# First full version of the gated Mamba and top-2 expert block: a hand-synchronised, stage-pipelined kernel over five engines

A Trainium2 kernel in raw Bass, reviewed for correctness before it was run.

## The reference

~~~python
import numpy as np
import jax
import jax.numpy as jnp
def _softmax(x, axis=-1):
    return jax.nn.softmax(x, axis=axis)
def _gelu(x):
    return jax.nn.gelu(x, approximate=True)
def _silu(x):
    return jax.nn.silu(x)
def _sigmoid(x):
    return jax.nn.sigmoid(x)
def _layernorm(x, axis=-1, eps=1e-05):
    m = jnp.mean(x, axis=axis, keepdims=True)
    v = jnp.var(x, axis=axis, keepdims=True)
    return (x - m) / jnp.sqrt(v + eps)
def _scatter_add(tgt, idx, src, axis=0):
    return tgt.at[idx].add(src)
def _segment_sum(src, seg, n):
    return jax.ops.segment_sum(src, seg, n)
kernel_name = 'mk_flamingo_gated_d1_seqx_r4_3d3011'
def setup_inputs(seed: int=0):
    np.random.seed(seed)
    _w = jnp.asarray
    def _rec_inputs():
        import jax
        import jax.numpy as jnp
        _rk = jax.random.key(seed)
        x = 4.136e-05 + 0.9999 * jax.random.normal(jax.random.fold_in(_rk, 1), (4, 512, 512), jnp.float32)
        _lenS = 512 - jax.random.randint(jax.random.fold_in(_rk, 7), (4,), 0, max(1, 512 // 4) + 1, jnp.int32)
        _lenS2 = 512 - jax.random.randint(jax.random.fold_in(_rk, 8), (4,), 0, max(1, 512 // 4) + 1, jnp.int32)
        _ctx_1024P = jax.random.normal(jax.random.fold_in(_rk, 11), (4, 16, 256), jnp.float32)
        _ctx_1024c = jax.random.dirichlet(jax.random.fold_in(_rk, 511), 0.3 * jnp.ones((16,), jnp.float32), (4, 512))
        _ctx_1024t = jnp.einsum('bsk,bkd->bsd', _ctx_1024c, _ctx_1024P)
        _ctx_1024t = _ctx_1024t * jax.lax.rsqrt(jnp.mean(jnp.square(_ctx_1024t)) + 1e-12) * 0.953939
        ctx_1024 = -0.000292821 + 1.00034 * (_ctx_1024t + 0.3 * jax.random.normal(jax.random.fold_in(_rk, 611), (4, 512, 256), jnp.float32))
        _g = jax.random.normal(jax.random.fold_in(_rk, 9001), (2, 1), jnp.float32)
        _g = jnp.sign(_g) * jnp.maximum(jnp.abs(_g), 1.0) + (_g == 0) * 1.0
        g_xattn = _g[0]
        g_ffn = _g[1]
        return (x, ctx_1024, g_xattn, g_ffn)
    x, ctx_1024, g_xattn, g_ffn = _rec_inputs()
    def _L0_xattn_setup():
        import jax, jax.numpy as jnp
        import numpy as np
        import math
        B, L, DM = (2, 512, 256)
        DS, DC, EXP = (16, 4, 2)
        DI = EXP * DM
        DR = math.ceil(DM / 16)
        DT_MIN, DT_MAX, DT_FLOOR = (0.001, 0.1, 0.0001)
        def _ssm_forward(hidden_states, z, in_proj_w, conv_w, conv_b, x_proj_w, dt_proj_w, dt_proj_b, A_log, D):
            b = hidden_states.shape[0]
            x = jnp.einsum('ed,bld->bel', in_proj_w, hidden_states)
            xp = jnp.pad(x, ((0, 0), (0, 0), (DC - 1, 0)))
            xc = jax.lax.conv_general_dilated(xp, conv_w[:, None, :], window_strides=(1,), padding='VALID', dimension_numbers=('NCH', 'OIH', 'NCH'), feature_group_count=DI)
            u = jax.nn.silu(xc + conv_b[None, :, None])
            x_dbl = jnp.einsum('ke,bel->bkl', x_proj_w, u)
            dt_lo = x_dbl[:, :DR]
            Bm = x_dbl[:, DR:DR + DS]
            Cm = x_dbl[:, DR + DS:]
            delta = jax.nn.softplus(jnp.einsum('er,brl->bel', dt_proj_w, dt_lo) + dt_proj_b[None, :, None])
            A = -jnp.exp(A_log)
            def step(state, xs):
                d_t, B_t, C_t, u_t = xs
                dA = jnp.exp(d_t[..., None] * A)
                state = state * dA + (d_t * u_t)[..., None] * B_t[:, None, :]
                y_t = jnp.einsum('ben,bn->be', state, C_t)
                return (state, y_t)
            xs = (jnp.moveaxis(delta, -1, 0), jnp.moveaxis(Bm, -1, 0), jnp.moveaxis(Cm, -1, 0), jnp.moveaxis(u, -1, 0))
            state0 = jnp.zeros((b, DI, DS), delta.dtype)
            _, ys = jax.lax.scan(step, state0, xs)
            y = jnp.moveaxis(ys, 0, -1)
            y = y + D[None, :, None] * u
            y = y * jax.nn.silu(z)
            return jnp.swapaxes(y, 1, 2)
        key = jax.random.key(seed)
        ks = jax.random.split(key, 8)
        hidden_states = jax.random.normal(ks[0], (B, L, DM), jnp.float32)
        z = jax.random.normal(ks[1], (B, DI, L), jnp.float32)
        in_proj_w = jax.random.normal(ks[2], (DI, DM), jnp.float32) * DM ** (-0.5)
        conv_w = jax.random.normal(ks[3], (DI, DC), jnp.float32) * DC ** (-0.5)
        conv_b = jnp.zeros((DI,), jnp.float32)
        x_proj_w = jax.random.normal(ks[4], (DR + 2 * DS, DI), jnp.float32) * DI ** (-0.5)
        dt_std = DR ** (-0.5)
        dt_proj_w = jax.random.uniform(ks[5], (DI, DR), jnp.float32, -dt_std, dt_std)
        dt = jnp.exp(jax.random.uniform(ks[6], (DI,), jnp.float32) * (math.log(DT_MAX) - math.log(DT_MIN)) + math.log(DT_MIN))
        dt = jnp.clip(dt, DT_FLOOR)
        dt_proj_b = dt + jnp.log(-jnp.expm1(-dt))
        A_log = jnp.log(jnp.broadcast_to(jnp.arange(1, DS + 1, dtype=jnp.float32), (DI, DS)))
        D = jnp.ones((DI,), jnp.float32)
        return dict(hidden_states=hidden_states, z=z, in_proj_w=in_proj_w, conv_w=conv_w, conv_b=conv_b, x_proj_w=x_proj_w, dt_proj_w=dt_proj_w, dt_proj_b=dt_proj_b, A_log=A_log, D=D)
    _L0_xattn_all = _L0_xattn_setup()
    _L0_xattn_in = {k: v for k, v in _L0_xattn_all.items() if k in ('in_proj_w', 'conv_w', 'conv_b', 'x_proj_w', 'dt_proj_w', 'dt_proj_b', 'A_log', 'D')}
    del _L0_xattn_all
    def _L0_ffn_setup():
        import jax, jax.numpy as jnp
        import numpy as np
        TOPK = 2
        key = jax.random.key(seed)
        ks = jax.random.split(key, 6)
        B, T, H, S, r, ad = (2, 1024, 512, 32, 16, 32)
        h = jax.random.normal(ks[0], (B, T, H), dtype=jnp.float32)
        Wr = jax.random.normal(ks[1], (S, H), dtype=jnp.float32) * 0.02
        U = jax.random.normal(ks[2], (S, H, r), dtype=jnp.float32) * 0.02
        V = jax.random.normal(ks[3], (S, r, H), dtype=jnp.float32) * 0.02
        attr = jax.random.normal(ks[4], (S, ad), dtype=jnp.float32) * 0.02
        Wa = jax.random.normal(ks[5], (1, ad), dtype=jnp.float32) * 0.02
        return {'h': h, 'Wr': Wr, 'U': U, 'V': V, 'attr': attr, 'Wa': Wa}
    _L0_ffn_all = _L0_ffn_setup()
    _L0_ffn_in = {k: v for k, v in _L0_ffn_all.items() if k in ('Wr', 'U', 'V', 'attr', 'Wa')}
    del _L0_ffn_all
    return {'x': x, 'ctx_1024': ctx_1024, 'g_xattn': g_xattn, 'g_ffn': g_ffn, 'L0_xattn_in_proj_w': _L0_xattn_in['in_proj_w'], 'L0_xattn_conv_w': _L0_xattn_in['conv_w'], 'L0_xattn_conv_b': _L0_xattn_in['conv_b'], 'L0_xattn_x_proj_w': _L0_xattn_in['x_proj_w'], 'L0_xattn_dt_proj_w': _L0_xattn_in['dt_proj_w'], 'L0_xattn_dt_proj_b': _L0_xattn_in['dt_proj_b'], 'L0_xattn_A_log': _L0_xattn_in['A_log'], 'L0_xattn_D': _L0_xattn_in['D'], 'L0_ffn_Wr': _L0_ffn_in['Wr'], 'L0_ffn_U': _L0_ffn_in['U'], 'L0_ffn_V': _L0_ffn_in['V'], 'L0_ffn_attr': _L0_ffn_in['attr'], 'L0_ffn_Wa': _L0_ffn_in['Wa']}
def reference(x, ctx_1024, g_xattn, g_ffn, L0_xattn_in_proj_w, L0_xattn_conv_w, L0_xattn_conv_b, L0_xattn_x_proj_w, L0_xattn_dt_proj_w, L0_xattn_dt_proj_b, L0_xattn_A_log, L0_xattn_D, L0_ffn_Wr, L0_ffn_U, L0_ffn_V, L0_ffn_attr, L0_ffn_Wa):
    import jax
    import jax.numpy as jnp
    def _L0_xattn_ref(hidden_states, z, in_proj_w, conv_w, conv_b, x_proj_w, dt_proj_w, dt_proj_b, A_log, D):
        import jax, jax.numpy as jnp
        import numpy as np
        import math
        B, L, DM = (2, 512, 256)
        DS, DC, EXP = (16, 4, 2)
        DI = EXP * DM
        DR = math.ceil(DM / 16)
        DT_MIN, DT_MAX, DT_FLOOR = (0.001, 0.1, 0.0001)
        def _ssm_forward(hidden_states, z, in_proj_w, conv_w, conv_b, x_proj_w, dt_proj_w, dt_proj_b, A_log, D):
            b = hidden_states.shape[0]
            x = jnp.einsum('ed,bld->bel', in_proj_w, hidden_states)
            xp = jnp.pad(x, ((0, 0), (0, 0), (DC - 1, 0)))
            xc = jax.lax.conv_general_dilated(xp, conv_w[:, None, :], window_strides=(1,), padding='VALID', dimension_numbers=('NCH', 'OIH', 'NCH'), feature_group_count=DI)
            u = jax.nn.silu(xc + conv_b[None, :, None])
            x_dbl = jnp.einsum('ke,bel->bkl', x_proj_w, u)
            dt_lo = x_dbl[:, :DR]
            Bm = x_dbl[:, DR:DR + DS]
            Cm = x_dbl[:, DR + DS:]
            delta = jax.nn.softplus(jnp.einsum('er,brl->bel', dt_proj_w, dt_lo) + dt_proj_b[None, :, None])
            A = -jnp.exp(A_log)
            def step(state, xs):
                d_t, B_t, C_t, u_t = xs
                dA = jnp.exp(d_t[..., None] * A)
                state = state * dA + (d_t * u_t)[..., None] * B_t[:, None, :]
                y_t = jnp.einsum('ben,bn->be', state, C_t)
                return (state, y_t)
            xs = (jnp.moveaxis(delta, -1, 0), jnp.moveaxis(Bm, -1, 0), jnp.moveaxis(Cm, -1, 0), jnp.moveaxis(u, -1, 0))
            state0 = jnp.zeros((b, DI, DS), delta.dtype)
            _, ys = jax.lax.scan(step, state0, xs)
            y = jnp.moveaxis(ys, 0, -1)
            y = y + D[None, :, None] * u
            y = y * jax.nn.silu(z)
            return jnp.swapaxes(y, 1, 2)
        return _ssm_forward(hidden_states, z, in_proj_w, conv_w, conv_b, x_proj_w, dt_proj_w, dt_proj_b, A_log, D)
    def _L0_ffn_ref(h, Wr, U, V, attr, Wa):
        import jax, jax.numpy as jnp
        import numpy as np
        TOPK = 2
        S = Wr.shape[0]
        sc = jnp.einsum('bth,sh->bts', h, Wr)
        _, idx = jax.lax.top_k(sc, TOPK)
        m = jax.nn.one_hot(idx, S, dtype=sc.dtype).sum(axis=-2)
        g = jax.nn.softmax(sc, axis=-1) * m
        g = g / (g.sum(axis=-1, keepdims=True) + 1e-08)
        hU = jnp.einsum('bth,shr->btsr', h, U)
        out = jnp.einsum('bts,btsr,srh->bth', g, hU, V)
        aw = jax.nn.sigmoid(attr @ Wa[0])
        gate = (g @ aw)[..., None]
        return out * (0.9 + 0.2 * gate)
    x = x + jnp.tanh(g_xattn[0]) * _L0_xattn_ref(ctx_1024, _layernorm(x, axis=-1), L0_xattn_in_proj_w, L0_xattn_conv_w, L0_xattn_conv_b, L0_xattn_x_proj_w, L0_xattn_dt_proj_w, L0_xattn_dt_proj_b, L0_xattn_A_log, L0_xattn_D)
    x = x + jnp.tanh(g_ffn[0]) * _L0_ffn_ref(_layernorm(x, axis=-1), L0_ffn_Wr, L0_ffn_U, L0_ffn_V, L0_ffn_attr, L0_ffn_Wa)
    return x
_drawn_inputs = setup_inputs
def setup_inputs(seed=0):
    import zlib
    import numpy as np
    out = dict(_drawn_inputs(seed))
    spreads = {'L0_xattn_conv_b': (0.0, 0.277), 'L0_xattn_D': (1.0, 0.2)}
    factors = {'L0_xattn_dt_proj_w': 6.489,
     'L0_xattn_dt_proj_b': 2.91,
     'L0_ffn_attr': 8.0,
     'L0_ffn_Wa': 8.0}
    for name, (base, spread) in spreads.items():
        noise = np.random.default_rng([zlib.crc32(name.encode()), seed]).standard_normal(out[name].shape)
        drawn = base * np.exp(spread * noise) if base else spread * noise
        out[name] = jnp.asarray(drawn.astype(out[name].dtype))
    for name, factor in factors.items():
        out[name] = (out[name] * factor).astype(out[name].dtype)
    return out
~~~

## The kernel

A first version; none has passed the check yet.

The kernel computes both residual branches in one raw Bass program. It software-pipelines four batches over seven stages, so that the input projection, the selective-scan preparation, the scan itself and the routed FFN of four different batches overlap. Each engine runs its own four-trip loop per stage. Counting semaphores start at `START = 16`, so that waits on earlier trips need no special case. The scan runs channel-major, its states are turned on the tensor engine, and y is accumulated token-major, so the FFN can consume it directly.

~~~python
from contextlib import ExitStack
import concourse.bass as bass
from concourse import mybir
ALU = mybir.AluOpType
ACT = mybir.ActivationFunctionType
F32 = mybir.dt.float32
I32 = mybir.dt.int32
U32 = mybir.dt.uint32
P = 128
Q = 4
EPS = 1e-5
GATE_EPS = 1e-8
START = 16
def flamingo(nc, x, ctx_t, g_xattn, g_ffn, in_w_t, conv_w, conv_b, x_w_t, dt_w_t, dt_b, a_log, d_skip,
             router_t, u_w, v_w, attr_t, attr_w, out):
    B, L, E = x.shape
    DM = ctx_t.shape[1]
    KD = DM // P
    DR = dt_w_t.shape[0]
    NS = a_log.shape[1]
    S = router_t.shape[1]
    R = u_w.shape[1] // S
    AD = attr_t.shape[0]
    TAPS = conv_w.shape[1]
    BROW = 32
    NB = NS // Q
    assert L == E == Q * P and NB == 4 and S * R == Q * P and TAPS == 4
    STAGES = range(-2, B + 1)
    def project_in(st):
        return 0 <= st + 2 < B
    def prepare_in(st):
        return 0 <= st + 1 < B
    def scan_in(st):
        return 0 <= st < B
    def ffn_in(st):
        return 0 <= st - 1 < B
    def turn_kinds(st):
        return ["h"] * ffn_in(st) + ["du"] * prepare_in(st) + ["hug"] * ffn_in(st) + ["z"] * scan_in(st)
    def turns_before(st):
        return sum(prepare_in(s) + Q * len(turn_kinds(s)) for s in STAGES if s < st)
    def turn(st, j, kind):
        if kind == "c":
            return turns_before(st)
        return turns_before(st) + 1 * prepare_in(st) + turn_kinds(st).index(kind) + len(turn_kinds(st)) * j
    with ExitStack() as ctx:
        def sb(name, shape, dt=F32):
            return ctx.enter_context(nc.sbuf_tensor(name, shape, dt))
        def psum(name, shape):
            return ctx.enter_context(nc.psum_tensor(name, shape, F32))
        def sem(name):
            return ctx.enter_context(nc.semaphore(name))
        ident = sb("ident", [P, P])
        iota_i = sb("iota_i", [P, S], I32)
        iota_f = sb("iota_f", [P, S])
        eps_c = sb("eps_c", [P, 1])
        minus_half = sb("minus_half", [P, 1])
        a_neg = sb("a_neg", [P, Q, NS])
        cw = sb("cw", [P, Q, TAPS])
        cb = sb("cb", [P, Q])
        dsk = sb("dsk", [P, Q])
        w_small = sb("w_small", [P, Q, BROW + NS])
        w_c = sb("w_c", [P, Q, NS])
        w_in = sb("w_in", [P, KD, P])
        w_dt = sb("w_dt", [DR + 1, P])
        router = sb("router", [P, Q, S])
        u_sb = sb("u_sb", [P, Q, S * R])
        v_sb = sb("v_sb", [P, Q, E])
        at_sb = sb("at_sb", [AD, S])
        wa_sb = sb("wa_sb", [AD, 1])
        wa_wide = sb("wa_wide", [AD, P])
        aw = sb("aw", [P, S])
        gx = sb("gx", [P, 1])
        gf = sb("gf", [P, 1])
        xs = sb("xs", [P, 3, Q, L])
        cx = sb("cx", [P, 2, KD, L])
        v = sb("v", [P, L])
        th = sb("th", [P, L])
        u = sb("u", [P, Q, L])
        xd = sb("xd", [DR + 1, L])
        xb = sb("xb", [BROW + NS, L])
        c_t = sb("c_t", [P, 2, Q, NS])
        sp = sb("sp", [P, L])
        delta = sb("delta", [P, 2, Q, L])
        du = sb("du", [P, 2, Q, L])
        dut = sb("dut", [P, L])
        zst = sb("zst", [P, 6])
        zmv = sb("zmv", [P, 2])
        zr = sb("zr", [P, 4])
        zh = sb("zh", [P, L])
        zt = sb("zt", [P, L])
        sz_t = sb("sz_t", [P, 2, Q, E])
        bbc = sb("bbc", [P, 4, L])
        dbu = sb("dbu", [P, 2, Q, L])
        state = sb("state", [P, 2, Q, L])
        acc = sb("acc", [P, 3, Q, E])
        fm = sb("fm", [P, E])
        x2 = sb("x2", [P, E])
        fst = sb("fst", [P, 6])
        fmv = sb("fmv", [P, 2])
        fr = sb("fr", [P, 3])
        h = sb("h", [P, E])
        h_t = sb("h_t", [P, Q, P])
        sc = sb("sc", [P, S])
        top = sb("top", [P, 8])
        top_i = sb("top_i", [P, 8], U32)
        top_f = sb("top_f", [P, 2])
        nmx = sb("nmx", [P, 1])
        ex = sb("ex", [P, S])
        z_sum = sb("z_sum", [P, 1])
        e1 = sb("e1", [P, S])
        e2 = sb("e2", [P, S])
        em = sb("em", [P, S])
        ga = sb("ga", [P, 8])
        gsc = sb("gsc", [P, S])
        gw = sb("gw", [P, S])
        hug = sb("hug", [P, S, R])
        hug_t = sb("hug_t", [P, Q, P])
        ot = sb("ot", [P, E])
        b_rows = nc.dram_tensor("b_rows", [B * NS, L], F32).ap()
        p_da = psum("p_da", [P, 2, L])
        p_st = psum("p_st", [P, 2, E])
        p_in = psum("p_in", [P, L])
        p_dl = psum("p_dl", [P, L])
        p_tr = psum("p_tr", [P, Q, P])
        p_f = psum("p_f", [P, E])
        s_w = sem("weights_loaded")
        s_x = [sem(f"x_loaded{i}") for i in range(3)]
        s_cx = [sem(f"ctx_loaded{i}") for i in range(2)]
        s_win = sem("w_in_loaded")
        s_wdt = sem("w_dt_loaded")
        s_bst = sem("b_stored")
        s_bbc = [sem(f"b_broadcast{i}") for i in range(4)]
        s_out = sem("out_stored")
        po_c = sem("pool_constants")
        ve_c = sem("dve_constants")
        stood = sem("stood")
        ac_c = sem("act_constants")
        pe_c = sem("pe_constants")
        pe_in = sem("pe_in_projected")
        pe_xd = sem("pe_small_projected")
        pe_dl = sem("pe_dt_projected")
        pe_turn = sem("pe_turned")
        pe_st = sem("pe_states_turned")
        pe_sc = sem("pe_scores")
        pe_hu = sem("pe_hu")
        pe_v = sem("pe_v")
        ac_v = sem("act_conv_started")
        ac_th = sem("act_tanh_v")
        ac_xd = sem("act_small_copied")
        ac_sp = sem("act_softplus")
        ac_du = sem("act_d_u")
        ac_z = sem("act_z")
        ac_turn = sem("act_turn_copied")
        ac_da = sem("act_decay")
        ac_h = sem("act_h")
        ac_sc = sem("act_scores_copied")
        ac_e = sem("act_exp_scores")
        ve_tap = sem("dve_taps")
        ve_u = sem("dve_u")
        ve_dl = sem("dve_delta")
        ve_zs = sem("dve_z_statistics")
        ve_z = sem("dve_z")
        ve_scan = sem("dve_scanned")
        ve_acc = sem("dve_accumulated")
        ve_f = sem("dve_residual_statistics")
        ve_top = sem("dve_top")
        ve_g = sem("dve_gates")
        ve_hug = sem("dve_gated")
        ve_out = sem("dve_out")
        po_dbu = sem("pool_dbu")
        po_du = sem("pool_du")
        po_f = sem("pool_f_scale")
        po_z = sem("pool_z_scale")
        N_W = 14
        block = ctx.enter_context(nc.Block())
        def started(eng, sems):
            for s in sems:
                eng.sem_inc(s, START)
        @block.sync
        def _(eng):
            def load_x(b):
                eng.dma_start(xs[:, b % 3], x[b].rearrange("(c p) l -> p c l", p=P)).then_inc(s_x[b % 3], 16)
            def load_ctx(b):
                eng.dma_start(cx[:, b % 2], ctx_t[b].rearrange("(k p) l -> p k l", p=P)).then_inc(s_cx[b % 2], 16)
            load_ctx(0)
            eng.dma_start(cw[:, :, :], conv_w.rearrange("(c p) k -> p c k", p=P)).then_inc(s_w, 16)
            eng.dma_start(w_c[:, :, :], x_w_t.rearrange("(c p) k -> p c k", p=P)[:, :, DR + NS:]).then_inc(s_w, 16)
            eng.dma_start(a_neg[:, :, :], a_log.rearrange("(c p) n -> p c n", p=P)).then_inc(s_w, 16)
            eng.dma_start(router[:, :, :], router_t.rearrange("(c p) s -> p c s", p=P)).then_inc(s_w, 16)
            eng.dma_start(at_sb[:, :], attr_t).then_inc(s_w, 16)
            with nc.allow_non_contiguous_dma(reason="one number for each channel"):
                eng.dma_start(cb[:, :], conv_b.rearrange("(c p) -> p c", p=P)).then_inc(s_w, 16)
                eng.dma_start(dsk[:, :], d_skip.rearrange("(c p) -> p c", p=P)).then_inc(s_w, 16)
                eng.dma_start(wa_sb[:, :], attr_w.rearrange("a k -> k a")).then_inc(s_w, 16)
                eng.dma_start(gx[:, :], g_xattn.partition_broadcast(P)).then_inc(s_w, 16)
                eng.dma_start(gf[:, :], g_ffn.partition_broadcast(P)).then_inc(s_w, 16)
            eng.wait_ge(po_c, 1)
            eng.dma_start(w_small[:, :, 0:DR], x_w_t.rearrange("(c p) k -> p c k", p=P)[:, :, 0:DR]).then_inc(s_w, 16)
            eng.dma_start(w_small[:, :, BROW:BROW + NS],
                          x_w_t.rearrange("(c p) k -> p c k", p=P)[:, :, DR:DR + NS]).then_inc(s_w, 16)
            load_x(0)
            load_ctx(1)
            eng.dma_start(u_sb[:, :, :], u_w.rearrange("(c p) n -> p c n", p=P)).then_inc(s_w, 16)
            eng.dma_start(v_sb[:, :, :], v_w.rearrange("(c p) n -> p c n", p=P)).then_inc(s_w, 16)
            load_x(1)
            load_x(2)
            in_blocks = in_w_t.rearrange("(k p) e -> p k e", p=P)
            dt_bias = dt_b.rearrange("(a e) -> a e", a=1)
            for st in STAGES:
                if prepare_in(st):
                    b = st + 1
                    eng.wait_ge(ac_xd, START + 2 * b + 2)
                    eng.dma_start(b_rows[b * NS:(b + 1) * NS, :], xb[BROW:BROW + NS, :]).then_inc(s_bst, 16)
                if project_in(st) and st + 2 >= 2:
                    eng.wait_ge(pe_in, START + Q * (st + 1))
                    load_ctx(st + 2)
                if 3 <= st + 1 < B:
                    eng.wait_ge(ve_f, START + 4 * Q * (st - 1))
                    load_x(st + 1)
                if scan_in(st):
                    eng.wait_ge(s_bst, 16 * (st + 1))
                if not (prepare_in(st) or project_in(st) or scan_in(st)):
                    continue
                with eng.Fori(0, Q) as j:
                    if project_in(st):
                        q = j + Q * (st + 2)
                        eng.wait_ge(pe_in, q + START)
                        eng.dma_start(w_in[:, :, :], in_blocks[:, :, bass.ds(j * P, P)]).then_inc(s_win, 16)
                    if prepare_in(st):
                        q = j + Q * (st + 1)
                        eng.wait_ge(pe_dl, q + START)
                        eng.dma_start(w_dt[0:DR, :], dt_w_t[:, bass.ds(j * P, P)]).then_inc(s_wdt, 16)
                        eng.dma_start(w_dt[DR:DR + 1, :], dt_bias[:, bass.ds(j * P, P)]).then_inc(s_wdt, 16)
                    if scan_in(st):
                        for i in range(NB):
                            n = j * NB + NS * st + i
                            eng.wait_ge(po_dbu, n - 3 + START)
                            row = b_rows[bass.ds(n, 1), :].rearrange("a l -> (a l)")
                            eng.dma_start(bbc[:, i, :], row.partition_broadcast(P)).then_inc(s_bbc[i], 16)
        @block.gpsimd
        def _(eng):
            started(eng, [po_dbu, po_du, po_f, po_z])
            eng.memset(w_small[:, :, :], 0.0).then_inc(po_c, 1)
            eng.memset(ident[:, :], 0.0).then_inc(po_c, 1)
            eng.memset(xd[:, :], 1.0).then_inc(po_c, 1)
            eng.memset(eps_c[:, :], EPS).then_inc(po_c, 1)
            eng.memset(minus_half[:, :], -0.5).then_inc(po_c, 1)
            eng.iota(iota_i[:, :], [[1, S]], base=0, channel_multiplier=0).then_inc(po_c, 1)
            eng.wait_ge(po_c, 6)
            eng.affine_select(out=ident[:, :], in_=ident[:, :], compare_op=ALU.not_equal, fill=1.0, base=0,
                              pattern=[[-1, P]], channel_multiplier=1).then_inc(po_c, 1)
            def times_b(st, j, i):
                b, n = st, j * NB + NS * st + i
                eng.wait_ge(s_bbc[i], (j + (Q * b + 1)) * 16)
                eng.wait_ge(ve_scan, (n - 1) * Q + START)
                eng.tensor_tensor(dbu[:, i % 2, :, :], du[:, b % 2, :, :],
                                  bbc[:, i:i + 1, :].to_broadcast([P, Q, L]), ALU.mult).then_inc(po_dbu, 1)
            def scale_of_f(st, j):
                f = j + Q * (st - 1)
                eng.wait_ge(ve_f, f * 4 + (START + 4))
                eng.wait_ge(ac_h, f + START)
                eng.tensor_tensor(fr[:, 0:1], fmv[:, 1:2], eps_c[:, :], ALU.add).then_inc(po_f, 1)
                eng.wait_ge(po_f, f * 3 + (START + 1))
                eng.tensor_tensor(fr[:, 1:2], fr[:, 0:1], minus_half[:, :], ALU.pow).then_inc(po_f, 1)
                eng.wait_ge(po_f, f * 3 + (START + 2))
                eng.sem_inc(stood, 1)
                eng.tensor_scalar(fr[:, 2:3], fmv[:, 0:1], fr[:, 1:2], -1.0, ALU.mult, ALU.mult).then_inc(po_f, 1)
            def scale_of_z(st, j):
                q = j + Q * st
                eng.wait_ge(ve_zs, q * 2 + (START + 2))
                eng.wait_ge(ac_z, q * 2 + START)
                eng.tensor_tensor(zr[:, 0:1], zmv[:, 1:2], eps_c[:, :], ALU.add).then_inc(po_z, 1)
                eng.wait_ge(po_z, q * 4 + (START + 1))
                eng.tensor_tensor(zr[:, 1:2], zr[:, 0:1], minus_half[:, :], ALU.pow).then_inc(po_z, 1)
                eng.wait_ge(po_z, q * 4 + (START + 2))
                eng.sem_inc(stood, 1)
                eng.tensor_scalar(zr[:, 2:3], zr[:, 1:2], 0.5, None, ALU.mult).then_inc(po_z, 1)
                eng.wait_ge(po_z, q * 4 + (START + 3))
                eng.sem_inc(stood, 1)
                eng.tensor_scalar(zr[:, 3:4], zmv[:, 0:1], zr[:, 2:3], -1.0, ALU.mult, ALU.mult).then_inc(po_z, 1)
            def times_u(st, j):
                b, q = st + 1, j + Q * (st + 1)
                eng.wait_ge(ve_dl, q + (START + 1))
                eng.wait_ge(ve_u, q + (START + 1))
                if b >= 2:
                    eng.wait_ge(po_dbu, NS * (b - 1) + START)
                eng.tensor_tensor(du[:, b % 2, bass.ds(j, 1), :], delta[:, b % 2, bass.ds(j, 1), :],
                                  u[:, bass.ds(j, 1), :], ALU.mult).then_inc(po_du, 1)
            for st in STAGES:
                if not (prepare_in(st) or ffn_in(st) or scan_in(st)):
                    continue
                if scan_in(st):
                    eng.wait_ge(po_du, START + Q * (st + 1))
                with eng.Fori(0, Q) as j:
                    if scan_in(st):
                        times_b(st, j, 0)
                        times_b(st, j, 1)
                    if ffn_in(st):
                        scale_of_f(st, j)
                    if scan_in(st):
                        scale_of_z(st, j)
                        times_b(st, j, 2)
                        times_b(st, j, 3)
                    if prepare_in(st):
                        times_u(st, j)
        @block.tensor
        def _(eng):
            started(eng, [pe_in, pe_xd, pe_dl, pe_turn, pe_st, pe_sc, pe_hu, pe_v])
            eng.wait_ge(po_c, 7)
            eng.wait_ge(s_w, 16 * N_W)
            eng.wait_ge(ve_c, 1)
            eng.matmul(p_f[:, 0:S], wa_wide[:, :], at_sb[:, :], start=True, stop=True).then_inc(pe_c, 1)
            eng.wait_ge(ac_c, 4)
            def in_projection(st, j):
                b, q = st + 2, j + Q * (st + 2)
                eng.wait_ge(s_cx[b % 2], 16 * (b // 2 + 1))
                eng.wait_ge(s_win, (q + 1) * 16)
                eng.wait_ge(ve_tap, q * 3 + START)
                for k in range(KD):
                    mm = eng.matmul(p_in[:, :], w_in[:, k, :], cx[:, b % 2, k, :], start=(k == 0), stop=(k == KD - 1))
                mm.then_inc(pe_in, 1)
            def small_projection(st):
                b = st + 1
                eng.wait_ge(ve_u, START + Q * (b + 1))
                eng.wait_ge(ve_dl, START + Q * b)
                for k in range(Q):
                    mm = eng.matmul(p_dl[0:BROW + NS, :], w_small[:, k, :], u[:, k, :], start=(k == 0), stop=(k == Q - 1))
                mm.then_inc(pe_xd, 1)
                if turn(st, 0, "c"):
                    eng.wait_ge(ac_turn, START + turn(st, 0, "c"))
                for t in range(Q):
                    for k in range(Q):
                        mm = eng.matmul(p_tr[:, 0, t * NS:(t + 1) * NS], u[:, k, t * P:(t + 1) * P], w_c[:, k, :],
                                        start=(k == 0), stop=(k == Q - 1))
                mm.then_inc(pe_turn, 1)
            def dt_projection(st, j):
                b, q = st + 1, j + Q * (st + 1)
                eng.wait_ge(s_wdt, (q + 1) * 32)
                eng.wait_ge(ac_xd, START + 2 * (b + 1))
                eng.wait_ge(ve_dl, q + START)
                eng.matmul(p_dl[:, :], w_dt[:, :], xd[:, :], start=True, stop=True).then_inc(pe_dl, 1)
            def turn_four(source, st, j, kind):
                eng.wait_ge(ac_turn, turn(st, j, kind) + START)
                for k in range(Q):
                    mm = eng.transpose(p_tr[:, k, :], source[:, k * P:(k + 1) * P], ident[:, :])
                mm.then_inc(pe_turn, 1)
            def turn_states(st, j, i):
                n = j * NB + NS * st + i
                for t in range(Q):
                    if t == 0:
                        eng.wait_ge(ve_scan, n * Q + (START + Q))
                    eng.wait_ge(ve_acc, n * Q + (START + t - 1))
                    for k in range(Q):
                        mm = eng.transpose(p_st[:, t % 2, k * P:(k + 1) * P], state[:, i % 2, k, t * P:(t + 1) * P],
                                           ident[:, :])
                    mm.then_inc(pe_st, 1)
            def scores_and_hu(st, j):
                f = j + Q * (st - 1)
                eng.wait_ge(ac_turn, turn(st, j, "h") + (START + 1))
                eng.wait_ge(ve_out, f + START)
                for k in range(Q):
                    mm = eng.matmul(p_f[:, 0:S], h_t[:, k, :], router[:, k, :], start=(k == 0), stop=(k == Q - 1))
                mm.then_inc(pe_sc, 1)
                eng.wait_ge(ac_sc, f + (START + 1))
                for k in range(Q):
                    mm = eng.matmul(p_f[:, :], h_t[:, k, :], u_sb[:, k, :], start=(k == 0), stop=(k == Q - 1))
                mm.then_inc(pe_hu, 1)
            def times_v(st, j):
                f = j + Q * (st - 1)
                eng.wait_ge(ac_turn, turn(st, j, "hug") + (START + 1))
                for k in range(Q):
                    mm = eng.matmul(p_f[:, :], hug_t[:, k, :], v_sb[:, k, :], start=(k == 0), stop=(k == Q - 1))
                mm.then_inc(pe_v, 1)
            for st in STAGES:
                if prepare_in(st):
                    small_projection(st)
                with eng.Fori(0, Q) as j:
                    if project_in(st):
                        in_projection(st, j)
                    if prepare_in(st):
                        dt_projection(st, j)
                    if scan_in(st):
                        turn_states(st, j, 0)
                    if ffn_in(st):
                        eng.wait_ge(ac_h, (j + Q * (st - 1)) + (START + 1))
                        turn_four(h, st, j, "h")
                        scores_and_hu(st, j)
                    if scan_in(st):
                        turn_states(st, j, 1)
                    if prepare_in(st):
                        eng.wait_ge(ac_du, (j + Q * (st + 1)) + (START + 1))
                        turn_four(dut, st, j, "du")
                    if scan_in(st):
                        turn_states(st, j, 2)
                    if ffn_in(st):
                        eng.wait_ge(ve_hug, (j + Q * (st - 1)) + (START + 1))
                        turn_four(hug[:, :, :].rearrange("p s r -> p (s r)"), st, j, "hug")
                        times_v(st, j)
                    if scan_in(st):
                        eng.wait_ge(ve_z, (j + Q * st) + (START + 1))
                        turn_four(zh, st, j, "z")
                        turn_states(st, j, 3)
        @block.scalar
        def _(eng):
            started(eng, [ac_v, ac_th, ac_xd, ac_sp, ac_du, ac_z, ac_turn, ac_da, ac_h, ac_sc, ac_e, s_out])
            eng.wait_ge(s_w, 16 * N_W)
            eng.activation(gx[:, :], gx[:, :], ACT.Tanh).then_inc(ac_c, 1)
            eng.activation(gf[:, :], gf[:, :], ACT.Tanh).then_inc(ac_c, 1)
            eng.activation(a_neg[:, :, :], a_neg[:, :, :], ACT.Exp).then_inc(ac_c, 1)
            eng.wait_ge(pe_c, 1)
            eng.activation(aw[:, :], p_f[:, 0:S], ACT.Exp, scale=-1.0).then_inc(ac_c, 1)
            eng.wait_ge(ve_c, 6)
            def conv_first(st, j):
                q = j + Q * (st + 2)
                eng.wait_ge(pe_in, q + (START + 1))
                eng.wait_ge(ve_u, q + START)
                eng.activation(v[:, :], p_in[:, :], ACT.Identity, bias=cb[:, bass.ds(j, 1)],
                               scale=cw[:, bass.ds(j, 1), TAPS - 1:TAPS].rearrange("p a b -> p (a b)")).then_inc(ac_v, 1)
            def tanh_v(st, j):
                q = j + Q * (st + 2)
                eng.wait_ge(ve_tap, q * 3 + (START + 3))
                eng.activation(th[:, :], v[:, :], ACT.Tanh).then_inc(ac_th, 1)
            def copy_small(st):
                b = st + 1
                eng.wait_ge(pe_xd, START + b + 1)
                eng.wait_ge(pe_dl, START + Q * b)
                eng.activation(xd[0:DR, :], p_dl[0:DR, :], ACT.Copy).then_inc(ac_xd, 1)
                if b:
                    eng.wait_ge(s_bst, 16 * b)
                eng.activation(xb[BROW:BROW + NS, :], p_dl[BROW:BROW + NS, :], ACT.Copy).then_inc(ac_xd, 1)
                eng.wait_ge(pe_turn, START + turn(st, 0, "c") + 1)
                if b >= 2:
                    eng.wait_ge(ve_acc, START + Q * NS * (b - 1))
                eng.activation(c_t[:, b % 2, :, :].rearrange("p t n -> p (t n)"), p_tr[:, 0, 0:Q * NS],
                               ACT.Copy).then_inc(ac_turn, 1)
            def softplus_tail(st, j, part):
                q = j + Q * (st + 1)
                if part == 0:
                    eng.wait_ge(pe_dl, q + (START + 1))
                    eng.wait_ge(ve_dl, q + START)
                    eng.activation(sp[:, :], p_dl[:, :], ACT.Abs).then_inc(ac_sp, 1)
                    eng.wait_ge(ac_sp, q * 3 + (START + 1))
                    eng.activation(sp[:, :], sp[:, :], ACT.Exp, scale=-1.0).then_inc(ac_sp, 1)
                else:
                    eng.wait_ge(ac_sp, q * 3 + (START + 2))
                    eng.activation(sp[:, :], sp[:, :], ACT.Ln, bias=1.0).then_inc(ac_sp, 1)
            def skip(st, j):
                q = j + Q * (st + 1)
                eng.wait_ge(ve_u, q + (START + 1))
                eng.activation(dut[:, :], u[:, bass.ds(j, 1), :].rearrange("p a l -> p (a l)"), ACT.Copy,
                               scale=dsk[:, bass.ds(j, 1)]).then_inc(ac_du, 1)
            def z_half(st, j, part):
                b, q = st, j + Q * st
                if part == 0:
                    eng.wait_ge(s_x[b % 3], 16 * (b // 3 + 1))
                    eng.wait_ge(po_z, q * 4 + (START + 4))
                    eng.wait_ge(ve_z, q + START)
                row = xs[:, b % 3, bass.ds(j, 1), :].rearrange("p a l -> p (a l)")
                eng.activation((zh, zt)[part][:, :], row, (ACT.Identity, ACT.Tanh)[part],
                               bias=zr[:, 3:4], scale=zr[:, 2:3]).then_inc(ac_z, 1)
            def copy_turn(dest, st, j, kind):
                eng.wait_ge(pe_turn, turn(st, j, kind) + (START + 1))
                eng.activation(dest, p_tr[:, :, :], ACT.Copy).then_inc(ac_turn, 1)
            def decay(st, j, i, k):
                b, tile = st, (j * NB + NS * st + i) * Q + k
                eng.wait_ge(ve_scan, tile + (START - 1))
                eng.activation(p_da[:, k % 2, :], delta[:, b % 2, k, :], ACT.Exp,
                               scale=a_neg[:, k, bass.ds(j * NB + i, 1)]).then_inc(ac_da, 1)
            def normed(st, j):
                f = j + Q * (st - 1)
                eng.wait_ge(po_f, f * 3 + (START + 3))
                eng.activation(h[:, :], x2[:, :], ACT.Identity, bias=fr[:, 2:3], scale=fr[:, 1:2]).then_inc(ac_h, 1)
            def copy_scores(st, j):
                f = j + Q * (st - 1)
                eng.wait_ge(pe_sc, f + (START + 1))
                eng.wait_ge(ve_g, f * 9 + START)
                eng.activation(sc[:, :], p_f[:, 0:S], ACT.Copy).then_inc(ac_sc, 1)
            def exp_scores(st, j):
                f = j + Q * (st - 1)
                eng.wait_ge(ve_top, f * 4 + (START + 2))
                eng.activation(ex[:, :], sc[:, :], ACT.Exp, bias=nmx[:, :], accum_out=z_sum[:, :]).then_inc(ac_e, 1)
            def store(st, j):
                f = j + Q * (st - 1)
                eng.wait_ge(ve_out, f + (START + 1))
                eng.dma_start(out[st - 1][bass.ds(j * P, P), :], ot[:, :]).then_inc(s_out, 16)
            for st in STAGES:
                if prepare_in(st):
                    copy_small(st)
                if scan_in(st):
                    eng.wait_ge(ve_dl, START + Q * (st + 1))
                with eng.Fori(0, Q) as j:
                    def decays(i, *ks):
                        if scan_in(st):
                            for k in ks:
                                decay(st, j, i, k)
                    decays(0, 0)
                    if project_in(st):
                        conv_first(st, j)
                    decays(0, 1)
                    if prepare_in(st):
                        skip(st, j)
                    decays(0, 2)
                    if prepare_in(st):
                        softplus_tail(st, j, 0)
                    decays(0, 3)
                    if prepare_in(st):
                        softplus_tail(st, j, 1)
                    if ffn_in(st):
                        normed(st, j)
                    decays(1, 0)
                    if scan_in(st):
                        z_half(st, j, 0)
                    decays(1, 1)
                    if scan_in(st):
                        z_half(st, j, 1)
                    decays(1, 2)
                    if ffn_in(st):
                        eng.wait_ge(pe_hu, (j + Q * (st - 1)) + START)
                        copy_turn(h_t[:, :, :], st, j, "h")
                    decays(1, 3)
                    if ffn_in(st):
                        copy_scores(st, j)
                    decays(2, 0)
                    if ffn_in(st):
                        exp_scores(st, j)
                    decays(2, 1)
                    if project_in(st):
                        tanh_v(st, j)
                    decays(2, 2)
                    if prepare_in(st):
                        b = st + 1
                        if b >= 3:
                            eng.wait_ge(ve_f, START + 4 * Q * (b - 2))
                        copy_turn(acc[:, b % 3, :, bass.ds(j * P, P)], st, j, "du")
                    decays(2, 3)
                    decays(3, 0, 1, 2)
                    if ffn_in(st):
                        eng.wait_ge(pe_v, (j + Q * (st - 1)) + START)
                        copy_turn(hug_t[:, :, :], st, j, "hug")
                    decays(3, 3)
                    if scan_in(st):
                        if st >= 2:
                            eng.wait_ge(ve_f, START + 4 * Q * (st - 1))
                        copy_turn(sz_t[:, st % 2, :, bass.ds(j * P, P)], st, j, "z")
                    if ffn_in(st):
                        store(st, j)
            eng.wait_ge(s_out, START + 16 * Q * B)
        @block.vector
        def _(eng):
            started(eng, [ve_tap, ve_u, ve_dl, ve_zs, ve_z, ve_scan, ve_acc, ve_f, ve_top, ve_g, ve_hug, ve_out])
            eng.wait_ge(s_w, 16 * N_W)
            eng.wait_ge(po_c, 7)
            eng.tensor_copy(wa_wide[:, :], wa_sb[:, :].to_broadcast([AD, P])).then_inc(ve_c, 1)
            eng.tensor_scalar(cw[:, :, :], cw[:, :, :], 0.5, None, ALU.mult).then_inc(ve_c, 1)
            eng.tensor_scalar(cb[:, :], cb[:, :], 0.5, None, ALU.mult).then_inc(ve_c, 1)
            eng.tensor_copy(iota_f[:, :], iota_i[:, :]).then_inc(ve_c, 1)
            eng.wait_ge(ac_c, 4)
            eng.tensor_scalar(a_neg[:, :, :], a_neg[:, :, :], -1.0, None, ALU.mult).then_inc(ve_c, 1)
            eng.tensor_scalar(aw[:, :], aw[:, :], 1.0, None, ALU.add).then_inc(ve_c, 1)
            eng.wait_ge(ve_c, 6)
            eng.reciprocal(aw[:, :], aw[:, :]).then_inc(ve_c, 1)
            eng.wait_ge(ve_c, 7)
            def taps(st, j):
                q = j + Q * (st + 2)
                eng.wait_ge(ac_v, q + (START + 1))
                for s in range(1, TAPS):
                    if s > 1:
                        eng.wait_ge(ve_tap, q * 3 + (START + s - 1))
                    eng.scalar_tensor_tensor(
                        out=v[:, s:], in0=p_in[:, 0:L - s], in1=v[:, s:], op0=ALU.mult, op1=ALU.add,
                        scalar=cw[:, bass.ds(j, 1), TAPS - 1 - s:TAPS - s].rearrange("p a b -> p (a b)"),
                    ).then_inc(ve_tap, 1)
            def silu_u(st, j):
                b, q = st + 2, j + Q * (st + 2)
                eng.wait_ge(ac_th, q + (START + 1))
                if b:
                    eng.wait_ge(pe_turn, START + turn(b - 2, 0, "c") + 1)
                    eng.wait_ge(po_du, q + (START - Q + 1))
                    eng.wait_ge(ac_du, q + (START - Q + 1))
                eng.scalar_tensor_tensor(out=u[:, bass.ds(j, 1), :].rearrange("p a l -> p (a l)"), in0=th[:, :],
                                         scalar=1.0, in1=v[:, :], op0=ALU.add, op1=ALU.mult).then_inc(ve_u, 1)
            def softplus(st, j):
                b, q = st + 1, j + Q * (st + 1)
                eng.wait_ge(ac_sp, q * 3 + (START + 3))
                if b >= 2:
                    eng.wait_ge(ac_da, START + Q * NS * (b - 1))
                    eng.wait_ge(po_du, START + Q * (b - 1))
                eng.scalar_tensor_tensor(out=delta[:, b % 2, bass.ds(j, 1), :].rearrange("p a l -> p (a l)"),
                                         in0=p_dl[:, :], scalar=0.0, in1=sp[:, :], op0=ALU.max,
                                         op1=ALU.add).then_inc(ve_dl, 1)
            def z_statistics(st, j):
                b, q = st, j + Q * st
                eng.wait_ge(s_x[b % 3], 16 * (b // 3 + 1))
                eng.wait_ge(ve_zs, q * 2 + START)
                eng.bn_stats(zst[:, :], xs[:, b % 3, bass.ds(j, 1), :].rearrange("p a l -> p (a l)")).then_inc(ve_zs, 1)
                eng.wait_ge(ve_zs, q * 2 + (START + 1))
                eng.wait_ge(po_z, q * 4 + START)
                eng.sem_inc(stood, 1)
                eng.bn_aggr(zmv[:, :], zst[:, :]).then_inc(ve_zs, 1)
            def silu_z(st, j):
                q = j + Q * st
                eng.wait_ge(ac_z, q * 2 + (START + 2))
                eng.scalar_tensor_tensor(out=zh[:, :], in0=zt[:, :], scalar=1.0, in1=zh[:, :], op0=ALU.add,
                                         op1=ALU.mult).then_inc(ve_z, 1)
            def scan(st, j, i, k):
                n = j * NB + NS * st + i
                if k == 0:
                    eng.wait_ge(po_dbu, n + (START + 1))
                    eng.wait_ge(pe_st, (n - 1) * Q + START)
                eng.wait_ge(ac_da, n * Q + (START + k + 1))
                eng.tensor_tensor_scan(state[:, i % 2, k, :], p_da[:, k % 2, :], dbu[:, i % 2, k, :], 0.0,
                                       ALU.mult, ALU.add).then_inc(ve_scan, 1)
            def accumulate(st, j, i, t):
                b, n = st, j * NB + NS * st + i
                eng.wait_ge(pe_st, n * Q + (START + t + 1))
                eng.wait_ge(ve_acc, n * Q + (START + t - Q + 1))
                eng.scalar_tensor_tensor(out=acc[:, b % 3, t, :], in0=p_st[:, t % 2, :],
                                         scalar=c_t[:, b % 2, t, bass.ds(j * NB + i, 1)], in1=acc[:, b % 3, t, :],
                                         op0=ALU.mult, op1=ALU.add).then_inc(ve_acc, 1)
            def residual(st, j):
                b, f = st - 1, j + Q * (st - 1)
                block_b = lambda t, depth: t[:, b % depth, bass.ds(j, 1), :].rearrange("p a l -> p (a l)")
                eng.wait_ge(ve_f, f * 4 + START)
                eng.tensor_tensor(fm[:, :], block_b(acc, 3), block_b(sz_t, 2), ALU.mult).then_inc(ve_f, 1)
                eng.wait_ge(ve_f, f * 4 + (START + 1))
                eng.wait_ge(ac_h, f + START)
                eng.wait_ge(ve_out, f + START)
                eng.scalar_tensor_tensor(out=x2[:, :], in0=fm[:, :], scalar=gx[:, :],
                                         in1=xs[:, b % 3, bass.ds(j, 1), :].rearrange("p a l -> p (a l)"),
                                         op0=ALU.mult, op1=ALU.add).then_inc(ve_f, 1)
                eng.wait_ge(ve_f, f * 4 + (START + 2))
                eng.bn_stats(fst[:, :], x2[:, :]).then_inc(ve_f, 1)
                eng.wait_ge(ve_f, f * 4 + (START + 3))
                eng.wait_ge(po_f, f * 3 + START)
                eng.sem_inc(stood, 1)
                eng.bn_aggr(fmv[:, :], fst[:, :]).then_inc(ve_f, 1)
            def best_two(st, j):
                f = j + Q * (st - 1)
                eng.wait_ge(ac_sc, f + (START + 1))
                eng.wait_ge(ve_g, f * 9 + START)
                eng.sem_inc(stood, 1)
                eng.max(top[:, :], sc[:, :]).then_inc(ve_top, 1)
                eng.wait_ge(ve_top, f * 4 + (START + 1))
                eng.wait_ge(ac_e, f + START)
                eng.tensor_scalar(nmx[:, :], top[:, 0:1], -1.0, None, ALU.mult).then_inc(ve_top, 1)
                eng.max_index(top_i[:, :], top[:, :], sc[:, :]).then_inc(ve_top, 1)
                eng.wait_ge(ve_top, f * 4 + (START + 3))
                eng.tensor_copy(top_f[:, :], top_i[:, 0:2]).then_inc(ve_top, 1)
            def gates(st, j):
                f = j + Q * (st - 1)
                made = lambda n: eng.wait_ge(ve_g, f * 9 + (START + n))
                eng.wait_ge(ac_e, f + (START + 1))
                eng.wait_ge(ve_top, f * 4 + (START + 4))
                eng.wait_ge(ve_hug, f + START)
                eng.scalar_tensor_tensor(out=e1[:, :], in0=iota_f[:, :], scalar=top_f[:, 0:1], in1=ex[:, :],
                                         op0=ALU.is_equal, op1=ALU.mult).then_inc(ve_g, 1)
                eng.scalar_tensor_tensor(out=e2[:, :], in0=iota_f[:, :], scalar=top_f[:, 1:2], in1=ex[:, :],
                                         op0=ALU.is_equal, op1=ALU.mult).then_inc(ve_g, 1)
                made(2)
                eng.scalar_tensor_tensor(out=em[:, :], in0=e1[:, :], scalar=1.0, in1=e2[:, :], op0=ALU.mult,
                                         op1=ALU.add, accum_out=ga[:, 0:1]).then_inc(ve_g, 1)
                made(3)
                eng.scalar_tensor_tensor(out=ga[:, 1:2], in0=z_sum[:, :], scalar=GATE_EPS, in1=ga[:, 0:1],
                                         op0=ALU.mult, op1=ALU.add).then_inc(ve_g, 1)
                eng.scalar_tensor_tensor(out=gsc[:, :], in0=em[:, :], scalar=1.0, in1=aw[:, :], op0=ALU.mult,
                                         op1=ALU.mult, accum_out=ga[:, 3:4]).then_inc(ve_g, 1)
                made(5)
                eng.reciprocal(ga[:, 2:3], ga[:, 1:2]).then_inc(ve_g, 1)
                made(6)
                eng.tensor_scalar(ga[:, 4:5], ga[:, 3:4], ga[:, 2:3], 0.2, ALU.mult, ALU.mult).then_inc(ve_g, 1)
                made(7)
                eng.tensor_scalar(ga[:, 5:6], ga[:, 4:5], 0.9, ga[:, 2:3], ALU.add, ALU.mult).then_inc(ve_g, 1)
                made(8)
                eng.tensor_scalar(gw[:, :], em[:, :], ga[:, 5:6], gf[:, :], ALU.mult, ALU.mult).then_inc(ve_g, 1)
                made(9)
                eng.wait_ge(pe_hu, f + (START + 1))
                eng.tensor_tensor(hug[:, :, :], p_f[:, :].rearrange("p (s r) -> p s r", r=R),
                                  gw[:, :].unsqueeze(2).to_broadcast([P, S, R]), ALU.mult).then_inc(ve_hug, 1)
            def add_out(st, j):
                f = j + Q * (st - 1)
                eng.wait_ge(pe_v, f + (START + 1))
                eng.wait_ge(s_out, f * 16 + START)
                eng.tensor_tensor(ot[:, :], p_f[:, :], x2[:, :], ALU.add).then_inc(ve_out, 1)
            for st in STAGES:
                if scan_in(st) or ffn_in(st):
                    eng.wait_ge(ac_turn, START + turns_before(st))
                with eng.Fori(0, Q) as j:
                    def scans(i):
                        if scan_in(st):
                            for k in range(Q):
                                scan(st, j, i, k)
                                if i:
                                    accumulate(st, j, i - 1, k)
                    if ffn_in(st):
                        residual(st, j)
                    if scan_in(st):
                        z_statistics(st, j)
                    scans(0)
                    scans(1)
                    if project_in(st):
                        taps(st, j)
                    if ffn_in(st):
                        best_two(st, j)
                    scans(2)
                    if prepare_in(st):
                        softplus(st, j)
                    if scan_in(st):
                        silu_z(st, j)
                    if ffn_in(st):
                        gates(st, j)
                    scans(3)
                    if project_in(st):
                        silu_u(st, j)
                    if ffn_in(st):
                        add_out(st, j)
                    if scan_in(st):
                        for t in range(Q):
                            accumulate(st, j, NB - 1, t)
def kernel(**inputs):
    import numpy as _np
    import concourse.bacc as _bacc
    from concourse import mybir as _mybir
    from concourse.bass_utils import run_bass_kernel_spmd as _run
    given = {k: _np.asarray(a) for k, a in inputs.items()}
    s, hdim, r = given["L0_ffn_U"].shape
    arrays = {
        "x": given["x"],
        "ctx_t": given["ctx_1024"].transpose(0, 2, 1),
        "g_xattn": given["g_xattn"],
        "g_ffn": given["g_ffn"],
        "in_w_t": given["L0_xattn_in_proj_w"].T,
        "conv_w": given["L0_xattn_conv_w"],
        "conv_b": given["L0_xattn_conv_b"],
        "x_w_t": given["L0_xattn_x_proj_w"].T,
        "dt_w_t": given["L0_xattn_dt_proj_w"].T,
        "dt_b": given["L0_xattn_dt_proj_b"],
        "a_log": given["L0_xattn_A_log"],
        "d_skip": given["L0_xattn_D"],
        "router_t": given["L0_ffn_Wr"].T,
        "u_w": given["L0_ffn_U"].transpose(1, 0, 2).reshape(hdim, s * r),
        "v_w": given["L0_ffn_V"].reshape(s * r, hdim),
        "attr_t": given["L0_ffn_attr"].T,
        "attr_w": given["L0_ffn_Wa"],
    }
    nc = _bacc.Bacc("TRN2", target_bir_lowering=False, num_devices=1)
    maps, args = {}, []
    for name, a in arrays.items():
        a = _np.ascontiguousarray(a)
        maps[f"in_{name}"] = a
        args.append(nc.dram_tensor(f"in_{name}", a.shape, _mybir.dt.from_np(a.dtype), kind="ExternalInput").ap())
    args.append(nc.dram_tensor("out_0", given["x"].shape, _mybir.dt.float32, kind="ExternalOutput").ap())
    flamingo(nc, *args)
    got = _run(nc, [maps], core_ids=[0])
    return got.results[0]["out_0"]
~~~

## The check

The check is the build for the chip, then a run in the instruction-level simulator with its race detector on. The run must end, and the outputs must be finite and agree with the reference within bounds. The ways it can end:

A. it passes
B. a data race: two accesses to the same memory (SBUF, PSUM or DRAM) that nothing orders, a PSUM bank conflict among them
C. a semaphore race: a wait that different increments can meet, or an increment or clear that is not ordered with a wait and can change what the wait sees
D. deadlock or hang: instructions wait on each other for ever, whether the build finds the cycle, the simulator stops, or the run times out
E. NaN or inf turns up in an output or on the way
F. wrong values: finite, but they differ from the reference by more than the check allows
G. a read of memory that was never written or still holds another tile's data, or an access out of bounds
H. the build refuses the kernel: no space, an operand or instruction that the hardware rules do not allow, or a check of the builder such as low-precision accumulation
I. the chip stops the program with an error

## The review, before the run

**Semaphore counts.** Increments per trip match the multipliers in the waits:
- `ve_tap` 3, `ac_sp` 3, `ve_f` 4, `ve_top` 4, `ve_g` 9.
- `po_f` 3, `po_z` 4, `ac_z` 2, `ve_zs` 2.
- `s_w` receives 14 DMAs and is waited on at `16 * N_W`, the total.
- `s_wdt` gets two DMAs per block and is waited on at `(q + 1) * 32`.
- Turns are issued on PE and copied on ACT in one order: c, then h, du, hug, z per trip.

**DMA semaphores with more than one transfer.** `s_bst` looks exposed, because sync issues the store of batch st+1 before waiting for batch st's store. However, `copy_small` waits `s_bst, 16 * b` before it rewrites `xb`, and the next store needs that copy's `ac_xd`. Only one store is ever in flight. `s_bbc[i]`, `s_win`, `s_x`, `s_cx` and `s_out` likewise have one transfer outstanding. `s_out` begins at 16 through `sem_inc`, ahead of its first DMA in ACT order.

**PSUM.** The tiles take 2+2+1+1+1+1 = 8 banks, which fits exactly.
- `p_da`: ACT waits `tile + (START - 1)`, so tile-2 is scanned before its bank is rewritten.
- `p_st`: PE waits `n * Q + (START + t - 1)`, so tile-2 is accumulated.
- `p_f` passes scores, ACT copy, hu, DVE gating, V product, `add_out`, next scores. Each hand-over has a wait.
- `p_dl` and `p_tr` alternate by `ac_xd`/`ve_dl` and `ac_turn`/`pe_turn`.
- The four c groups in one bank run one after another. By the Trainium skill's PSUM page, a later start clears bits and not data.

**Buffer reuse.**
- `u` block j is overwritten only after the c turn, `po_du` and `ac_du` of the previous batch.
- `delta`, `du`, `c_t` and `sz_t` have two slots and `acc` and `xs` three. Their waits name the right batch: for b = 3, `START + 4 * Q * (b - 2)` = 32 is the end of batch 0's residuals.
- `bbc` waits for product n-4, `dbu` for scan n-2, `state` for turns n-2.
- `dut`, `h` and `zh` are rewritten only after ACT itself copied the previous turn.

**Least trusted place.** `residual` reads `acc` with no wait on `ve_acc`, although the last accumulations of the previous stage ran on the same engine just before. The skill's VectorE page warns that program order does not make such a read safe.
- At j = 0 it reads block 0. PE's turn t = 2 of the last n waits `ve_acc >= nQ + START + 1`, so accumulation t = 0 has finished. DVE's accumulation t = 2 then waits for that turn through `pe_st`. The order therefore holds transitively.
- Blocks 1 to 3 are read after a wait on `ve_f`, whose increment follows all the accumulations in DVE order. This covers stage 4 too, where no scan runs.

**Deadlock.** Stage 1, where all roles run, was traced.
- ACT blocks on the h copy before decay (1,3). PE needs accumulation (0,1) for that, which needs only decay (1,1).
- The du copy needs accumulation (1,1), hence decay (2,1), which ACT issues earlier.
- The hug copy needs accumulation (2,1), hence decay (3,1), also earlier.
- In its loop, Sync needs only work of the previous trip. No cycle was found. Stages -2 to 0 and 2 to 4 are subsets.

**Layout and numerics.**
- Conv tap `TAPS - 1 - s` pairs with shift s.
- The halved conv gives silu as v(1 + tanh v), and z is handled the same way.
- Softplus is max(x,0) + ln(1 + exp(-|x|)), so no overflow.
- B rows start at partition 32.
- The ones row of `xd` carries the dt bias.
- The gates equal em / (sum + 1e-8 Z), times 0.9 + 0.2 gate.
- U and V reshape consistently.

**Space and operand rules.** SBUF sums to about 209,300 bytes per partition against about 212,800 usable, so it is tight but fits with padding of the small tiles. No DVE instruction takes two PSUM inputs, and GpSimd never touches PSUM. Remaining build doubts are `pow` on GpSimd, the accumulator form of `scalar_tensor_tensor`, and the number of register-valued waits. `stood` is incremented by two engines, but nothing waits on it.

**Uninitialised reads.** `w_small` and `xd` are filled before partial writes. The unused rows of `xb` and columns of `ga` are never read.

Chances: A 64%, B 10%, C 4%, D 4%, E 1%, F 6%, G 2%, H 8%, I 1%.

Forecast: A

## The result

The version passed the check.

## Why

No earlier try and no run with a part left out is shown, so the pass speaks for the program as a whole and confirms no single reason. The reasons below come from reading the code, and every slip named is not run.

**Two-slot rings.** A decay waits `eng.wait_ge(ve_scan, tile + (START - 1))`. That value is reached after `tile - 1` scans, so tile-2, the last user of `p_da[:, k % 2, :]`, is done. A value one lower would let ACT write a bank that DVE is still scanning. The same arithmetic holds elsewhere:
- `(n - 1) * Q + START` on `ve_scan` means the scans of n-2 are done before `dbu` is rewritten.
- The same value on `pe_st` protects `state`.
- `START + t - 1` on `ve_acc` protects `p_st`.

**Stage hand-over.** `acc` is first written by ACT (the "du" copy) and then added to by DVE, and `c_t` and `sz_t` also come from ACT. DVE waits `eng.wait_ge(ac_turn, START + turns_before(st))` at the head of each scan or FFN stage. `turns_before` gives 5, 14, 31, 48 and 60 for stages 0 to 4. This equals the copies ACT has issued: one for c per prepared batch, and four trips of `turn_kinds`. Leaving out the `prepare_in(s)` term would shift every later turn wait.

**`acc` read by `residual`.** No line waits on `ve_acc` directly.
- Blocks 0 and 1 are closed through PE. Its turns t = 2 and t = 3 of the last n wait for accumulations 0 and 1, and DVE then waits for those turns on `pe_st`.
- Where a scan also runs (stages 1 to 3), the accumulations of the first trip wait on `ve_acc` for the last n. So every block is finished before j = 1 reads its own.
- Only in stage 4 do blocks 2 and 3 rest on later DVE instructions having completed, seen through `ve_f`.

**Order on ACT.** In stages 1 to 3 the h copy stands after `decays(1, 2)`. On PE, `turn_states(st, j, 0)` stands before the h turn, and its t = 3 turn needs accumulation (0, 1). DVE issues that after scan (1, 1), which needs decay (1, 1), already issued by ACT. With the h copy moved ahead of `decays(1, 1)`, ACT would wait for PE, PE for DVE and DVE for ACT. The du and hug copies have the same margin: decays (2, 1) and (3, 1) come before them.

**Store of B rows.** One `xb` serves every batch. `eng.wait_ge(s_bst, 16 * b)` comes before its rewrite, and the next store waits for that copy on `ac_xd`. So only one transfer counts on `s_bst` at a time. With that wait the copy cannot race with the store's read, and two transfers cannot fill one count.

**`u` and `p_f`.** `silu_u` overwrites block j only after the c turn, `po_du` and `ac_du` of the batch before. `p_f` passes from engine to engine with a wait at each step: `pe_sc`, `ac_sc`, `pe_hu`, `ve_hug` (then the hug turn's `ac_turn`), `pe_v`, `ve_out`.

**Values.** With `cw` and `cb` halved, `(th + 1) * v` is silu. Softplus takes the exponent of `-|x|`, so it cannot overflow. `z_sum * GATE_EPS + ga[:, 0:1]` is the reference's denominator multiplied through by the softmax sum.

**Not settled.** The pass does not show how close any token's second and third router scores lie, how near the error came to its bound, or what `stood` is for: two engines raise it and nothing waits on it.

## On a chip

The activation functions are table fits on the chip, and the Trainium skill's "ScalarE: Activation LUTs" page reports `exp` off by up to 165 ULP. Whether the simulator reproduces those fits is not shown, so a token whose second and third router scores nearly tie could be routed differently there. The stage 4 reads of `acc` blocks 2 and 3 also rest on in-order completion on DVE rather than on a wait for their own increment; this comes from the code.

## The review in hindsight

The forecast was right. Two steps decided it. One was chasing `residual`'s read of `acc` through PE's `ve_acc` wait and DVE's `pe_st` wait. The other was placing each blocking ACT copy against the decay that PE's turns need.

One closure is looser than it reads. The review first cites that program order does not make a same-engine read safe. It then closes blocks 1 to 3 with a `ve_f` increment that "follows all the accumulations in DVE order", which needs in-order completion and does not say so. Sharper lines were available: block 1 is covered through PE just as block 0 is, and in stages 1 to 3 `accumulate`'s own wait on `ve_acc` covers the rest. Only blocks 2 and 3 in stage 4 need the weaker argument.

The build doubts, `pow` on GpSimd, the accumulator form and the number of register-valued waits, were left open with 8% on H. No printed line could close them, and the pass did.

## What to carry to other kernels

In a hand-synchronised pipeline, turn each wait into "which instance is finished" with real numbers, and compare it with the last user of that slot. Where a read has no wait on its writer's semaphore, look for a chain through another engine, and note apart the cases that rest only on one engine's order. For deadlock, list each blocking wait in an engine's order beside the work that its producer needs from that same engine, and check that this work is issued earlier. Check that each semaphore has one DMA in flight, or that the wait is for the total of every DMA issued on it so far.
